# A change to a kernel

A Trainium2 kernel in raw Bass. Each change is traced through the code before it is run; then its result is given, and at the end why.

## The inputs

From the reference program:

~~~python
kernel_name = 'mk_metaformer_d4_conv_nhwc256_r2_9624d7'
~~~

The reference program's inputs, by name, type and shape:

~~~text
x: float32 [8, 32, 32, 128]
L0_conv_w1: float32 [128, 16]
L0_conv_b1: float32 [16]
L0_conv_w2: float32 [16, 128]
L0_conv_b2: float32 [128]
L0_conv_gamma: float32 [128]
L0_conv_beta: float32 [128]
L0_conv_moving_mean: float32 [128]
L0_conv_moving_var: float32 [128]
L0_ffn_gate_w: float32 [128, 8]
L0_ffn_gate_b: float32 [8]
L0_ffn_w1: float32 [8, 128, 512]
L0_ffn_b1: float32 [8, 512]
L0_ffn_w2: float32 [8, 512, 128]
L0_ffn_b2: float32 [8, 128]
L1_conv_W1: float32 [128, 32]
L1_conv_b1: float32 [32]
L1_conv_W2: float32 [32, 72]
L1_conv_b2: float32 [72]
L1_ffn_Wg: float32 [128, 8]
L1_ffn_bg: float32 [8]
L1_ffn_W1: float32 [8, 128, 512]
L1_ffn_b1: float32 [8, 512]
L1_ffn_W2: float32 [8, 512, 128]
L1_ffn_b2: float32 [8, 128]
L2_conv_base_weight: float32 [128, 128]
L2_conv_spline_weight: float32 [128, 128, 9]
L2_conv_spline_scaler: float32 [128, 128]
L2_conv_bn_base_gamma: float32 [128]
L2_conv_bn_base_beta: float32 [128]
L2_conv_bn_base_mean: float32 [128]
L2_conv_bn_base_var: float32 [128]
L2_conv_bn_spline_gamma: float32 [128]
L2_conv_bn_spline_beta: float32 [128]
L2_conv_bn_spline_mean: float32 [128]
L2_conv_bn_spline_var: float32 [128]
L2_ffn_gate_w: float32 [128, 8]
L2_ffn_gate_b: float32 [8]
L2_ffn_W1: float32 [8, 128, 256]
L2_ffn_b1: float32 [8, 256]
L2_ffn_W2: float32 [8, 256, 128]
L2_ffn_b2: float32 [8, 128]
L3_conv_W: float32 [128, 128]
L3_ffn_gate_w: float32 [128, 16]
L3_ffn_gate_b: float32 [16]
L3_ffn_w1: float32 [16, 128, 256]
L3_ffn_w2: float32 [16, 128, 256]
L3_ffn_w3: float32 [16, 256, 128]
~~~

## The kernel

This version passes the check below. Parts that the changes do not touch are left out, as marked.

~~~python
from contextlib import ExitStack
import numpy as np
import concourse.bass as bass
from concourse import mybir
ALU = mybir.AluOpType
ACT = mybir.ActivationFunctionType
AX = mybir.AxisListType
F32 = mybir.dt.float32
BF16 = mybir.dt.bfloat16
I32 = mybir.dt.int32
P = 128
C = 128
B, HH, WW = 8, 32, 32
IMG = HH * WW
N = B * IMG
NT = N // P
TPB = IMG // P
BANK = 512
ROW = C + 2
# ... lines 20 to 32 left out
        self.base = 0
class Chain:
    def __init__(self, eng, sem, before):
        self.eng, self.sem, self.before, self.n = eng, sem, before, 0
    def note(self, ins):
        self.n += 1
        ins.then_inc(self.sem.h, 1)
    def settle(self):
        self.eng.wait_ge(self.sem.h, self.before + self.n)
    def link(self, ins):
        self.note(ins)
        self.settle()
def past(i, k):
    return not isinstance(i, int) or i >= k
# ... lines 47 to 63 left out
def spelled_out(n, unroll, body):
    for i in range(n):
        body(i, i % unroll)
class Core:
    def __init__(self, nc, ctx, ins, out):
        self.nc, self.ctx, self.ins, self.out = nc, ctx, ins, out
        self.sems = {}
        def sb(name, shape, dt=F32):
            return ctx.enter_context(nc.sbuf_tensor(name, shape, dt))
        self.sb = sb
        self.x = sb("residual", [P, NT, C])
        self.ch = sb("channel_major", [P, B * 34 * 34])
        self.rows0 = sb("rows_first_choice", [P, NT, ROW])
        self.rows1 = sb("rows_second_choice", [P, NT, ROW])
        self.wts = sb("expert_weights", [P, 12288])
        self.ps = ctx.enter_context(nc.psum_tensor("psum", [P, 8, BANK], F32))
        self.xn = self.flat(self.rows0)[:, 0:N].rearrange("p (t c) -> p t c", c=C)
        self.mixed = self.flat(self.rows1)[:, 0:N]
        self.ident = sb("identity", [P, P])
# ... lines 83 to 94 left out
        self.stats = sb("bn_stats", [P, NT, 6])
        self.mean = sb("mean", [P, NT])
        self.var4 = sb("four_variances", [P, NT])
# ... lines 98 to 104 left out
    def flat(t):
        return t[:].rearrange("p t c -> p (t c)")
    def sem(self, name):
        if name not in self.sems:
            self.sems[name] = Sem(self.ctx.enter_context(self.nc.semaphore(name)))
        return self.sems[name]
# ... lines 111 to 163 left out
STAT_OPS = 6
def finish_stats(dve, k, ch, tiles=slice(0, NT)):
    mean, var4, spare = k.mean[:, tiles], k.var4[:, tiles], k.rstd[:, tiles]
    def col(j):
        return k.stats[:, tiles, j]
    ch.note(dve.tensor_tensor(mean, col(1), col(4), ALU.add))
    ch.note(dve.tensor_tensor(var4, col(1), col(4), ALU.subtract))
    ch.note(dve.tensor_tensor(spare, col(2), col(5), ALU.add))
    ch.settle()
    ch.note(dve.tensor_scalar(mean, mean, 0.5, None, ALU.mult))
    ch.link(dve.tensor_tensor(var4, var4, var4, ALU.mult))
    ch.link(dve.scalar_tensor_tensor(out=var4, in0=spare, scalar=4.0 / C, in1=var4, op0=ALU.mult, op1=ALU.add))
def norm_mixer(k, layer, spline=None):
# ... lines 177 to 181 left out
    s_back = [k.sem(f"rows_back{b}") for b in range(B)]
# ... lines 183 to 186 left out
    def when(name, n):
        return s[name].h, s[name].base + n
    with ExitStack() as ctx, nc.Block() as block:
# ... lines 190 to 245 left out
        def _(pe):
            if spline:
                spline.turn(pe)
            for b in range(B):
# ... lines 250 to 253 left out
                for t in range(TPB):
                    bank, at = 2 * (b % 2) + t // 4, (t % 4) * P
# ... lines 256 to 258 left out
        def _(act):
# ... lines 260 to 266 left out
            def normalise(b):
                for t in (b * TPB + j for j in by_scalar):
                    ins = act.activation(k.xn[:, t, :], k.x[:, t, :], ACT.Identity, scale=k.rstd[:, t:t + 1],
                                         bias=k.var4[:, t:t + 1])
                ins.then_inc(s["norm_rest"].h, 1)
# ... lines 272 to 304 left out
class Router:
    BANK_A, BANK_B = 6, 7
    def __init__(self, k, layer, ctx, mixed, mixed_ready, room=None, scalar_norm=False, halves=None, folded=None):
# ... lines 308 to 317 left out
        self.place_ops = 3 + 3 * K + 2 + (4 if f["capacity"] else 0)
# ... lines 319 to 324 left out
        def sb(name, shape, dt=F32):
            nonlocal taken
            size = int(np.prod(shape[1:]))
            if room is None or dt == BF16 or taken + size > room.shape[1]:
                return ctx.enter_context(nc.sbuf_tensor(f"{name}_{layer}", shape, dt))[:]
            view = room[:, taken:taken + size]
            taken += size
            view = view if dt == F32 else view.bitcast(dt)
            if len(shape) == 2:
                return view
            letters = "abc"[:len(shape) - 1]
            return view.rearrange(f"p ({' '.join(letters)}) -> p {' '.join(letters)}",
                                  **{x: n for x, n in zip(letters, shape[1:])})
# ... lines 338 to 356 left out
        self.ntf = sb("tiles", [P, E])
# ... lines 358 to 369 left out
    def when(self, name, n):
        return self.s[name].h, self.s[name].base + n
# ... lines 372 to 380 left out
    def load_gate(self, sp):
        gate_w, gate_b = ffn_inputs(self.k, self.layer)[:2]
        sp.dma_start(self.gw[:], gate_w).then_inc(self.s["gate_loaded"].h, 16)
        sp.dma_start(self.gb[:], gate_b.partition_broadcast(P)).then_inc(self.s["gate_loaded"].h, 16)
        sp.wait_ge(*self.when("gate_loaded", 32))
    def load_weights(self, sp):
        for dst, src in expert_weight_loads(self.k, self.layer):
            sp.dma_start(dst, src).then_inc(self.s["weights_loaded"].h, 16)
    def send_pad(self, sp, e):
        row = sp.value_load(self.padi[0:1, e:e + 1], min_val=0, max_val=self.E * REGION)
        sp.dma_start(self.k.dispatched[bass.ds(row, P), :], self.k.pad_rows[:]).then_inc(self.s["pads_sent"].h, 16)
    def load_table(self, sp, part):
        k, lo, hi = self.k, (0, self.first_tiles)[part], (self.first_tiles, self.T)[part]
        sp.wait_ge(*self.when("plan_ready", part + 1))
        for j, table in enumerate((k.tile_expert, k.tile_row)):
            sp.dma_start(table[0:1, lo:hi], self.plani[0:hi - lo, part, j:j + 1]).then_inc(self.s["table_loaded"].h, 16)
        sp.wait_ge(*self.when("table_loaded", 32 * (part + 1)))
    def turn_back(self, pe, b):
# ... lines 399 to 403 left out
        sem, n = self.mixed_ready(b)
        pe.wait_ge(sem.h, n)
        if b:
            pe.wait_ge(*self.when("place_step", (b - 1) * self.place_ops + 2))
        mixed = self.mixed(b)
        for t in range(TPB):
            bank, at = (self.BANK_A, self.BANK_B)[t // 4], (t % 4) * P
            ins = pe.transpose(self.k.ps[:, bank, at:at + P], mixed[:, t * P:(t + 1) * P], self.k.ident[:])
        ins.then_inc(self.s["mix_turned"].h, 1)
    def turn_rows(self, pe, b):
        pe.wait_ge(*self.when("rows_ready", b + 1))
        for t in range(TPB):
            bank, at = (self.BANK_A, self.BANK_B)[t // 4], (t % 4) * P
# ... lines 417 to 439 left out
        ch = Chain(dve, self.s["route_reset"], self.s["route_reset"].base)
# ... lines 441 to 455 left out
    def add_half(self, dve, b, h):
        k = self.k
        ch = Chain(dve, self.s["add_step"], self.s["add_step"].base + b * self.stat_ops + h * (1 + TPB // 2))
        dve.wait_ge(*self.mixed_ready(b, h))
        tiles = slice(b * TPB + h * TPB // 2, b * TPB + (h + 1) * TPB // 2)
# ... lines 461 to 465 left out
    def add(self, dve, b):
        if self.halves:
            ch = self.add_half(dve, b, 1)
            ch.settle()
            finish_stats(dve, self.k, ch, slice(b * TPB, (b + 1) * TPB))
            return
        k, tiles = self.k, slice(b * TPB, (b + 1) * TPB)
        ch = Chain(dve, self.s["add_step"], self.s["add_step"].base + b * self.stat_ops)
        if self.folded:
            dve.wait_ge(*self.when("sum_kept", b + 1))
        else:
            dve.wait_ge(*self.when("mix_turned", b + 1))
            xs = k.x[:, tiles, :].rearrange("p t c -> p (t c)")
            both = k.ps[:, self.BANK_A:self.BANK_B + 1, :].rearrange("p a n -> p (a n)")
            ch.link(dve.tensor_tensor(xs, xs, both, ALU.add))
        for t in range(b * TPB, (b + 1) * TPB):
            ch.note(dve.bn_stats(k.stats[:, t, :], k.x[:, t, :]))
        ch.settle()
        finish_stats(dve, k, ch, tiles)
        assert ch.n == self.stat_ops
    def norm(self, dve, b):
        k, tiles = self.k, slice(b * TPB, (b + 1) * TPB)
        dve.wait_ge(*self.when("route_root", b + 1))
        dve.reciprocal(k.rstd[:, tiles], k.rstd[:, tiles]).then_inc(self.s["route_rstd"].h, 1)
# ... lines 490 to 493 left out
        ins.then_inc(self.s["rows_ready"].h, 1)
        self.address(dve, b)
    def invert(self, dve, b):
        k, tiles = self.k, slice(b * TPB, (b + 1) * TPB)
        dve.wait_ge(*self.when("route_root", b + 1))
        dve.reciprocal(k.rstd[:, tiles], k.rstd[:, tiles]).then_inc(self.s["route_rstd"].h, 1)
        dve.wait_ge(*self.when("route_rstd", 2 * b + 1))
        dve.scalar_tensor_tensor(out=k.var4[:, tiles], in0=k.mean[:, tiles], scalar=-1.0, in1=k.rstd[:, tiles],
                                 op0=ALU.mult, op1=ALU.mult).then_inc(self.s["route_rstd"].h, 1)
        self.address(dve, b)
    def address(self, dve, b):
        k, tiles = self.k, slice(b * TPB, (b + 1) * TPB)
        for c in range(self.K):
            src = k.token_id1[:, tiles] if self.K == 1 else k.token_id[:, tiles, c]
            dve.tensor_copy(self.rows[c][:].bitcast(I32)[:, tiles, C], src)
    def choose(self, dve, b):
        k, E, K = self.k, self.E, self.K
        lg, lg2, oh, top, ex, msk = self.lg, self.lg2, self.oh, self.top, self.ex, self.msk
        ch = Chain(dve, self.s["choose_step"], self.s["choose_step"].base + b * self.choose_ops)
        def best_of(logits, c):
            best, tie = top[:, 2 * c, :], top[:, 2 * c + 1, :]
            ch.link(dve.tensor_reduce(best, logits, AX.X, ALU.max))
            ch.link(dve.tensor_tensor(oh[c][:], logits, self.over_e(best), ALU.is_equal))
            ch.link(dve.tensor_tensor(oh[c][:], oh[c][:], self.over_t(k.rank[:, 0:E]), ALU.mult))
            ch.link(dve.tensor_reduce(tie, oh[c][:], AX.X, ALU.max))
            ch.link(dve.tensor_tensor(oh[c][:], oh[c][:], self.over_e(tie), ALU.is_equal))
        dve.wait_ge(*self.when("logits_ready", b + 1))
        if b == 0:
            dve.wait_ge(*self.when("gate_loaded", 32))
        logits = k.ps[:, self.BANK_B, 0:TPB * E].rearrange("p (t e) -> p t e", e=E)
        ch.link(dve.tensor_tensor(lg[:], logits, self.over_t(self.gb[:]), ALU.add))
        best_of(lg[:], 0)
        if K == 2:
            ch.link(dve.scalar_tensor_tensor(out=lg2[:], in0=oh[0][:], scalar=-1e30, in1=lg[:],
                                             op0=ALU.mult, op1=ALU.add))
            best_of(lg2[:], 1)
            dve.tensor_tensor(msk[:, 0:TPB, :], oh[0][:], oh[1][:], ALU.add).then_inc(self.s["chosen"].h, 1)
            ch.note(dve.tensor_tensor(ex[:, :, E], top[:, 2, :], top[:, 0, :], ALU.subtract))
        else:
            dve.tensor_copy(msk[:, 0:TPB, :], oh[0][:]).then_inc(self.s["chosen"].h, 1)
        ch.note(dve.tensor_tensor(ex[:, :, 0:E], lg[:], self.over_e(top[:, 0, :]), ALU.subtract))
        assert ch.n == self.choose_ops, ch.n
    def place(self, dve, b):
        k, E, K, f = self.k, self.E, self.K, self.f
        oh, pos, tmp, exo, wsum = self.oh, self.pos, self.tmp, self.exo, self.wsum
        tiles = slice(b * TPB, (b + 1) * TPB)
        ch = Chain(dve, self.s["place_step"], self.s["place_step"].base + b * self.place_ops)
# ... lines 541 to 563 left out
        dve.tensor_copy(k.rows0[:, tiles, C + 1], w0).then_inc(self.s["slots_ready"].h, 1)
        if K == 2:
            dve.tensor_tensor(k.rows1[:, tiles, C + 1], w0, exo[:, :, E], ALU.mult).then_inc(self.s["slots_ready"].h, 1)
        assert ch.n == self.place_ops, ch.n
        if b == self.first_images - 1:
            self.plan_first(dve)
    def columns(self, ch, dve, part, n):
        here, jumps = self.seg_end[:, 0:n], self.seg_jump[:, 0:n]
        tile, row = self.planf[:, part, 0:1], self.planf[:, part, 1:2]
        mine = self.my_tile[:, part:part + 1]
        ch.note(dve.scalar_tensor_tensor(out=self.seg_tmp[:, 0, 0:n], in0=here, scalar=mine, in1=self.seg_step[:, 0:n],
                                         op0=ALU.is_le, op1=ALU.mult, accum_out=tile))
        ch.link(dve.scalar_tensor_tensor(out=self.seg_tmp[:, 1, 0:n], in0=here, scalar=mine, in1=jumps,
                                         op0=ALU.is_le, op1=ALU.mult, accum_out=row))
        ch.note(dve.tensor_scalar(tile, tile, float(self.E - 1), None, ALU.min))
        ch.link(dve.tensor_scalar(row, row, self.my_row[:, part:part + 1], float(self.E * REGION), ALU.add, ALU.min))
        dve.tensor_copy(self.plani[:, part, :], self.planf[:, part, :]).then_inc(self.s["plan_ready"].h, 1)
    def plan_first(self, dve):
        k, E = self.k, self.E
        whole = self.seg_len[:, 0:E]
        ch = Chain(dve, self.s["plan_step"], self.s["plan_step"].base)
        dve.wait_ge(*self.when("place_step", self.first_images * self.place_ops))
# ... lines 586 to 592 left out
    def plan_second(self, dve):
        k, E, n = self.k, self.E, 2 * self.E
        whole, start, jump = self.seg_len[:, 0:E], self.seg_start, self.seg_jump
        ch = Chain(dve, self.s["plan_step"], self.s["plan_step"].base + self.plan_ops)
        dve.wait_ge(*self.when("place_step", B * self.place_ops))
# ... lines 598 to 605 left out
        ch.link(dve.scalar_tensor_tensor(out=start[:, E:n], in0=whole, scalar=float(P), in1=start[:, 0:E], op0=ALU.mult,
                                         op1=ALU.add))
        ch.note(dve.tensor_tensor_scan(self.seg_end[:], self.seg_ones[:], self.seg_len[:], 0.0, ALU.mult, ALU.add))
        ch.link(dve.tensor_tensor(jump[:], start[:, 1:n + 1], start[:, 0:n], ALU.subtract))
        ch.link(dve.scalar_tensor_tensor(out=jump[:], in0=self.seg_len[:], scalar=float(-P), in1=jump[:], op0=ALU.mult,
                                         op1=ALU.add))
# ... lines 612 to 614 left out
    def fold_bank(b):
        return 2 + 2 * (b % 2)
    def keep_sum(self, act, b):
        k, tiles = self.k, slice(b * TPB, (b + 1) * TPB)
        act.wait_ge(*self.when("mix_turned", b + 1))
        bank = self.fold_bank(b)
        act.activation(k.x[:, tiles, :].rearrange("p t c -> p (t c)"),
                       k.ps[:, bank:bank + 2, :].rearrange("p a n -> p (a n)"), ACT.Copy).then_inc(self.s["sum_kept"].h, 1)
    def root(self, act, b):
        k, tiles = self.k, slice(b * TPB, (b + 1) * TPB)
# ... lines 625 to 637 stand in the diff
        if b:
            act.wait_ge(*self.when("logits_ready", b))
        act.activation(self.turned[:], k.ps[:, self.BANK_A:self.BANK_B + 1, :].rearrange("p a n -> p (a n)"),
                       ACT.Copy).then_inc(self.s["rows_kept"].h, 1)
        if self.K == 2:
            act.activation(k.rows1[:, tiles, 0:C], k.rows0[:, tiles, 0:C], ACT.Copy).then_inc(self.s["rows_copied"].h, 1)
    def exp(self, act, b):
        act.wait_ge(*self.when("choose_step", (b + 1) * self.choose_ops))
        if b:
            act.wait_ge(*self.when("slots_ready", self.K * b))
        act.activation(self.exo[:], self.ex[:], ACT.Exp).then_inc(self.s["exp_ready"].h, 1)
    def send_tile(self, pool, b, t):
        for c in range(self.K):
            pool.indirect_dma_start(
                out=self.k.dispatched,
                out_offset=bass.IndirectOffsetOnAxis(ap=self.slot[:, b % 2, c, t:t + 1], axis=0),
                in_=self.rows[c][:, b * TPB + t, :],
                in_offset=None).then_inc(self.s[("even_sent", "odd_sent")[b % 2]].h, 16)
    def slots_known(self, pool, b):
        K = self.K
# ... lines 658 to 669 left out
    def tensor_between(self, pe, b, n, after):
        for step, part in zip(after, (self.turn_back, self.turn_rows, self.gate, self.rank)):
            if b and n == step:
                part(pe, b - 1)
    def vector_between(self, dve, b, n, after):
        for step, part in zip(after, (self.add, self.norm, self.choose, self.place)):
            if b and n == step:
                part(dve, b - 1)
    def scalar_between(self, act, b, n, after):
        for step, part in zip(after, (self.root, self.keep_rows, self.exp)):
            if b and n == step:
                part(act, b - 1)
    def done(self):
        E, K = self.E, self.K
        self.k.advance(mix_turned=0 if self.halves else B, sum_kept=B if self.folded else 0, add_step=B * self.stat_ops, route_root=B,
                       route_rstd=2 * B if self.scalar_norm else B, rows_ready=B, rows_turned=B,
                       rows_kept=B, rows_copied=B if K == 2 else 0, gate_loaded=32, logits_ready=B,
                       choose_step=B * self.choose_ops, chosen=B, exp_ready=B, ranked=B,
                       place_step=B * self.place_ops, slots_ready=K * B, even_sent=8 * NT * K, odd_sent=8 * NT * K, pads_ready=1, pads_sent=16 * E,
                       plan_step=self.plan_ops, route_reset=self.reset_ops, plan_ready=2, table_loaded=64)
def expert_weight_loads(k, layer):
# ... lines 691 to 693 left out
    first, second = expert_weight_views(k, layer)
# ... lines 695 to 701 left out
def expert_weight_views(k, layer):
# ... lines 703 to 705 left out
    first = k.wts[:, 0:E * wide].rearrange("p (e f) -> p e f", e=E)
# ... lines 707 to 715 left out
class Experts:
    PSX, PSH, PSY = 0, 2, 4
    HB = 4
    def __init__(self, k, layer, ctx, route, load_next=None):
        nc, f = k.nc, FFN[layer]
        self.load_next = load_next
        self.k, self.layer, self.f, self.route, self.tail = k, layer, f, route, TAILS[layer]
# ... lines 723 to 728 left out
        self.first, self.second = expert_weight_views(k, layer)
# ... lines 730 to 733 left out
        self.s = {n: k.sem(n) for n in names}
        self.s_row = [k.sem(f"slot_rows{r}") for r in range(RING)]
        self.s_out = [k.sem(f"results_sent{r}") for r in range(RING)]
# ... lines 737 to 739 left out
        def room(rows, a, n):
            at = taken[rows]
# ... lines 742 to 750 left out
        if self.b2 is not None:
            self.b2rows, self.wb = room(0, E, C), room(0, 4, C)
            self.bcol = ctx.enter_context(nc.sbuf_tensor(f"bias_columns_{layer}", [P, E * J], F32))
    def when(self, name, n):
        return self.s[name].h, self.s[name].base + n
# ... lines 756 to 759 left out
    def weights_here(self, eng):
        sem = self.k.sem("weights_loaded")
        eng.wait_ge(sem.h, sem.base + self.loads)
    def tiles(self, eng, step):
# ... lines 764 to 780 left out
    def sync(self, sp):
        k, route = self.k, self.route
        def load(t, u):
# ... lines 784 to 786 left out
            sp.dma_start(self.rt[:, u, :], k.dispatched[bass.ds(row, P), :]).then_inc(self.s_row[u].h, 16)
# ... lines 788 to 819 left out
    def tensor(self, pe):
        k, f, route, s_row = self.k, self.f, self.route, self.s_row
        def turn_rows(t, u):
            pe.wait_ge(s_row[u].h, s_row[u].base + (t - u) * (16 // RING) + 16)
            pe.transpose(k.ps[:, self.PSX + u % 2, 0:P], self.rt[:, u, 0:C], k.ident[:]).then_inc(self.s["x_turned"].h, 1)
# ... lines 825 to 842 left out
        back, rows, gate, rank = self.tail["pe"]
        def step(t, u, last):
            at = t if isinstance(t, int) else -1
# ... lines 846 to 867 left out
    def scalar(self, act):
        k, f, route = self.k, self.f, self.route
        def copy_weights(t, u):
# ... lines 871 to 873 left out
            act.activation(self.wc[:, u % 2, :], self.first[:, bass.ds(e, 1), :].rearrange("p a f -> p (a f)"),
                           ACT.Copy).then_inc(self.s["w_copied"].h, 1)
        def activate(t, u):
# ... lines 877 to 887 left out
            for j in range(self.J):
                cols = slice(j * P, (j + 1) * P)
                ins = act.activation(self.hs[:, u % self.HB, cols], k.ps[:, self.PSH + u % 2, cols], f["act"],
                                     bias=self.bcol[:, bass.ds(e * self.J + j, 1)])
            ins.then_inc(self.s["act_ready"].h, 1)
            act.activation(self.wb[:, u % 4, :], self.b2rows[:, bass.ds(e, 1), :].rearrange("p a c -> p (a c)"), ACT.Copy,
                           scale=self.rt[:, u, C + 1:C + 2]).then_inc(self.s["bias_weighted"].h, 1)
        root, keep, exp = self.tail["act"]
        def step(t, u, last):
            at = t if isinstance(t, int) else -1
# ... lines 898 to 919 left out
    def vector(self, dve):
        k, f, route = self.k, self.f, self.route
# ... lines 922 to 937 left out
        def scale(t, u):
# ... lines 939 to 963 left out
        add, norm, choose, place, plan = self.tail["dve"]
        def step(t, u, last):
            at = t if isinstance(t, int) else -1
# ... lines 967 to 997 left out
    def gpsimd(self, pool):
        k, route, T = self.k, self.route, self.T
        last = pool.to_reg(N * self.K - 1)
# ... lines 1001 to 1031 left out
def mixer_fractal(k):
# ... lines 1033 to 1037 left out
    def when(name, n):
        return s[name].h, s[name].base + n
# ... lines 1040 to 1045 left out
    with ExitStack() as ctx, nc.Block() as block:
        def sb(name, shape, dt=F32):
            return ctx.enter_context(nc.sbuf_tensor(name, shape, dt))
# ... lines 1049 to 1081 left out
        def place_of(b, t):
            return k.ps[:, Router.fold_bank(b) + t // 4, (t % 4) * P:(t % 4 + 1) * P]
# ... lines 1084 to 1099 left out
        route = Router(k, 0, ctx, None, None, room=w[:, 8192:10024], scalar_norm=True, folded=fold_late)
# ... lines 1101 to 1345 left out
def mixer_involution(k, load_next):
    nc, i = k.nc, k.ins
    RED = i["L1_conv_W1"].shape[1]
    TAPS = 9
    GROUPS = i["L1_conv_W2"].shape[1] // TAPS
    GC = C // GROUPS
    PER = 2 * TAPS
# ... lines 1353 to 1356 left out
    PREP = 1 + 5 + 8 + 3 + 1
    def when(name, n):
        return s[name].h, s[name].base + n
    ch4 = k.ch[:].rearrange("p (b h w) -> p b h w", b=B, h=34)
    with ExitStack() as ctx, nc.Block() as block:
        def sb(name, shape, dt=F32):
            return ctx.enter_context(nc.sbuf_tensor(name, shape, dt))
# ... lines 1364 to 1379 left out
        route = Router(k, 1, ctx, mixed, lambda b: (s["inv_stored"], s["inv_stored"].base + 2 * (b + 1)))
# ... lines 1381 to 1461 left out
        def _(act):
            act.wait_ge(*when("inv_loaded", loads))
            def bias(b, half):
# ... lines 1465 to 1474 left out
                act.activation(hid_b[2 * RED:3 * RED, half, :], rest[2 * RED:3 * RED, :], ACT.Copy).then_inc(s["inv_part"].h, 1)
            def store(b, half):
                act.wait_ge(*when("inv_sum", b * PER + (half + 1) * TAPS))
                act.activation(mixed(b)[:, half * BANK:(half + 1) * BANK], k.ps[:, 4 + half, :],
                               ACT.Copy).then_inc(s["inv_stored"].h, 1)
# ... lines 1480 to 1494 left out
        def _(dve):
# ... lines 1496 to 1516 left out
            dve.wait_ge(*when("inv_prep", PREP))
# ... lines 1518 to 1532 left out
            for b in range(B):
                for n in range(PER):
                    half, tap = n // TAPS, n % TAPS
                    dve.wait_ge(*when("inv_kernel", b * PER + n + 1))
                    if b * PER + n >= 4:
                        dve.wait_ge(*when("inv_sum", b * PER + n - 3))
# ... lines 1539 to 1550 left out
class SplineWeights:
# ... lines 1552 to 1554 left out
    BANK = 4
    def __init__(self, k, ctx):
# ... lines 1557 to 1559 left out
        def sb(name, shape, dt=F32):
            return ctx.enter_context(nc.sbuf_tensor(name, shape, dt))
        self.base_w = sb("base_w", [P, C])
        late = k.flat(k.rows1)[:, 6 * TPB * ROW:]
# ... lines 1564 to 1572 left out
        self.s = {n: k.sem(n) for n in ("spl_loaded", "spl_const", "spl_step", "spl_root", "spl_combined", "spl_wturned",
                                        "spl_ranged")}
    def when(self, name, n):
        return self.s[name].h, self.s[name].base + n
    def load(self, sp):
        i, sem = self.k.ins, self.s["spl_loaded"]
        load_columns(sp, sem, self.vec, [i[f"L2_conv_bn_{a}_{b}"] for a in ("base", "spline")
                                         for b in ("gamma", "beta", "mean", "var")])
        sp.dma_start(self.base_w[:], i["L2_conv_base_weight"]).then_inc(sem.h, 16)
        sp.dma_start(self.spw[:], i["L2_conv_spline_weight"]).then_inc(sem.h, 16)
        sp.dma_start(self.scl[:], i["L2_conv_spline_scaler"]).then_inc(sem.h, 16)
# ... lines 1584 to 1590 left out
        ch = Chain(dve, self.s["spl_step"], self.s["spl_step"].base)
# ... lines 1592 to 1600 left out
        ch.note(dve.scalar_tensor_tensor(out=combined[:, 1:TERMS, :].rearrange("p t c -> p c t"), in0=spw[:, :, 5:8],
                                         scalar=-2.0, in1=spw[:, :, 1:4], op0=ALU.mult, op1=ALU.add))
        ch.settle()
        ch.note(dve.tensor_reduce(combined[:, 0, :], slopes, AX.X, ALU.add))
        ch.note(dve.scalar_tensor_tensor(out=junk.rearrange("p (c t) -> p c t", t=KN), in0=spw[:], scalar=1.0,
                                         in1=self.at_zero[:].unsqueeze(1).to_broadcast([P, C, KN]), op0=ALU.mult,
                                         op1=ALU.mult, accum_out=level[:, 0:1]))
# ... lines 1608 to 1614 left out
        ch.note(dve.scalar_tensor_tensor(out=level[:, 0:1], in0=level[:, 0:1], scalar=bn[:, 1, 1:2], in1=bn[:, 1, 2:3],
                                         op0=ALU.mult, op1=ALU.add))
# ... lines 1617 to 1619 left out
    def roots(self, act):
        act.wait_ge(*self.when("spl_loaded", 16 * 11))
        for j in range(2):
            act.activation(self.bn[:, j, 0:1], self.vec[:, 4 * j + 3:4 * j + 4], ACT.Sqrt,
                           bias=self.k.eps3).then_inc(self.s["spl_root"].h, 1)
    def turn(self, pe):
        pe.wait_ge(*self.when("spl_combined", 1))
        for t in range(self.TERMS):
            ins = pe.transpose(self.k.ps[:, self.BANK, t * P:(t + 1) * P], self.combined[:, t, :], self.k.ident[:])
        ins.then_inc(self.s["spl_wturned"].h, 1)
# ... lines 1630 to 1633 left out
def mixer_spline(k, weights):
# ... lines 1635 to 1638 left out
    s = {n: k.sem(n) for n in names}
    def when(name, n):
        return s[name].h, s[name].base + n
    with ExitStack() as ctx, nc.Block() as block:
        def sb(name, shape, dt=F32):
            return ctx.enter_context(nc.sbuf_tensor(name, shape, dt))
# ... lines 1645 to 1649 left out
        route = Router(k, 2, ctx, lambda b: k.ch[:, b * IMG:(b + 1) * IMG],
                       lambda b: (s["spl_mixed"], s["spl_mixed"].base + b + 1))
# ... lines 1652 to 1665 left out
        def _(dve):
# ... lines 1667 to 1691 left out
            for b in range(B):
                if b:
# ... lines 1694 to 1696 left out
                    route.choose(dve, b - 1)
                add_base(b)
                if b:
                    route.place(dve, b - 1)
            ex.vector(dve)
        @block.scalar
        def _(act):
            act.wait_ge(s["spl_v"].h, s["spl_v"].base + k.spline_pre)
            act.wait_ge(*weights.when("spl_wturned", 1))
            for t in range(TERMS):
                act.activation(spt[:, t, :], k.ps[:, weights.BANK, t * P:(t + 1) * P], ACT.Identity,
                               scale=rng[:, 2:3]).then_inc(s["spl_wcopied"].h, 1)
            for b in range(B):
                if b:
                    route.root(act, b - 1)
# ... lines 1712 to 1714 left out
                act.activation(silu[:, b % 2, :], k.ps[:, 0:2, :].rearrange("p a n -> p (a n)"), ACT.Silu, scale=bn[:, 0, 1:2],
                               bias=bn[:, 0, 2:3]).then_inc(s["spl_silu"].h, 1)
                if b:
                    route.keep_rows(act, b - 1)
                    route.exp(act, b - 1)
            ex.scalar(act)
        @block.tensor
        def _(pe):
            pe.wait_ge(*when("spl_wcopied", TERMS))
            pe.matmul(k.ps[:, 0, 0:1], spt[:, 0, :], rng[:, 0:1], start=True, stop=True).then_inc(s["spl_shift"].h, 1)
            def half(b, h):
                return k.ch[:, b * IMG + h * BANK:b * IMG + (h + 1) * BANK]
            def mix(b):
# ... lines 1728 to 1738 left out
                for j in range(BENDS):
                    pe.wait_ge(*when("spl_basis", BENDS * b + j + 1))
                    for h in range(2):
                        ins = pe.matmul(k.ps[:, 2 + 2 * (b % 2) + h, :], spt[:, 1 + j, :],
                                        basis(b)[:, j, h * BANK:(h + 1) * BANK], start=False, stop=(j == BENDS - 1))
                ins.then_inc(s["spl_used"].h, 1)
            for b in range(B):
                if b:
                    route.turn_back(pe, b - 1)
                mix(b)
                if b:
                    route.turn_rows(pe, b - 1)
                    route.gate(pe, b - 1)
                    route.rank(pe, b - 1)
            ex.tensor(pe)
    ex.done()
# ... lines 1755 to 1789 stand in the diff
        def _(pool):
            route.send_most(pool)
# ... lines 1792 to 1881 stand in the diff
                          xft[:, b * IMG + h * BANK:b * IMG + (h + 1) * BANK], start=True, stop=True).then_inc(s["att_sim"].h, 1)
# ... lines 1883 to 1902 stand in the diff
def finish(k):
    nc = k.nc
    s_add, s_out = k.sem("last_added"), k.sem("stored")
    src = k.returned[:].rearrange("(t p k) c -> p t (k c)", p=P, k=2)
    dst = k.out.rearrange("b h w c -> (b h w) c").rearrange("(t p) c -> p t c", p=P)
    with ExitStack() as ctx, nc.Block() as block:
        buf = [k.flat(k.rows0)[:, 0:4 * TPB * 2 * C].rearrange("p (b t c) -> p b t c", b=4, t=TPB),
               k.flat(k.rows1)[:, 0:4 * TPB * 2 * C].rearrange("p (b t c) -> p b t c", b=4, t=TPB)]
        s_each = [k.sem(f"rows_back{b}") for b in range(B)]
        @block.sync
        def _(sp):
            for b in range(B):
                sp.dma_start(buf[b // 4][:, b % 4], src[:, b * TPB:(b + 1) * TPB, :]).then_inc(s_each[b].h, 16)
# ... lines 1916 to 1926 left out
                    dve.wait_ge(s_add.h, 2 * b + c + 1)
def build(nc, ins, out):
    with ExitStack() as ctx:
        k = Core(nc, ctx, ins, out)
        constants(k)
        norm_mixer(k, 0)
        mixer_fractal(k)
        norm_mixer(k, 1)
        with ExitStack() as spline_ctx:
            weights = SplineWeights(k, spline_ctx)
# ... lines 1937 to 1943 stand in the diff
         "L0_conv_w1", "L0_conv_b1", "L0_conv_w2", "L0_conv_b2", "L0_conv_gamma", "L0_conv_beta",
         "L0_conv_moving_mean", "L0_conv_moving_var",
         "L0_ffn_gate_w", "L0_ffn_gate_b", "L0_ffn_w1", "L0_ffn_b1", "L0_ffn_w2", "L0_ffn_b2",
         "L1_conv_W1", "L1_conv_b1", "L1_conv_W2", "L1_conv_b2",
         "L1_ffn_Wg", "L1_ffn_bg", "L1_ffn_W1", "L1_ffn_b1", "L1_ffn_W2", "L1_ffn_b2",
         "L2_conv_base_weight", "L2_conv_spline_weight", "L2_conv_spline_scaler",
         "L2_conv_bn_base_gamma", "L2_conv_bn_base_beta", "L2_conv_bn_base_mean", "L2_conv_bn_base_var",
         "L2_conv_bn_spline_gamma", "L2_conv_bn_spline_beta", "L2_conv_bn_spline_mean", "L2_conv_bn_spline_var",
         "L2_ffn_gate_w", "L2_ffn_gate_b", "L2_ffn_W1", "L2_ffn_b1", "L2_ffn_W2", "L2_ffn_b2",
         "L3_conv_W", "L3_ffn_gate_w", "L3_ffn_gate_b", "L3_ffn_w1", "L3_ffn_w2", "L3_ffn_w3"]
# ... lines 1954 to 1957 left out
    arrays, ins = {}, {}
# ... lines 1959 to 1961 left out
        ins[name] = nc.dram_tensor(f"in_{name}", a.shape, F32, kind="ExternalInput").ap()
# ... lines 1963 to 1966 left out
~~~

## The check

Each version is built for the chip and then run in the instruction-level simulator with its race detector on. The run must end, and the outputs must be finite and agree with the reference within bounds. A version can fail by a data race, a semaphore race, a deadlock, NaN or inf, wrong values, a read of memory that it has not written, or a refusal by the build. The simulator fills memory that was never written with NaN and refuses most reads of bytes that still belong to an earlier tile. The race detector takes semaphore waits and drains, with what follows from them, as order. Queue order serves between TensorE's matmuls and transposes, except in the row-tile case below; on another engine it does not order a compute instruction's write after an earlier compute instruction's read, whatever the distance. It also counts as data races, when nothing orders them, two engines on one PSUM bank and 32-partition quadrant, reads included; two matmuls from different row tiles of one tiling mode into one bank and quadrant; and two Pool instructions in which different Q7 cores both read or both write the same 16 partitions, the cores being counted from each operand's start partition. A wait on an engine's compute instruction covers its earlier compute instructions. Most reads of SBUF or PSUM bytes last written under another tensor's name are refused, padding included.

## Change 1, to the kernel above

~~~diff
--- before.py
+++ after.py
@@ -625,13 +625,15 @@
         act.wait_ge(*self.when("add_step", (b + 1) * self.stat_ops))
         act.activation(k.rstd[:, tiles], k.var4[:, tiles], ACT.Sqrt, bias=k.eps5,
                        scale=0.25).then_inc(self.s["route_root"].h, 1)
-    def normalise(self, act, b):
+    def normalise(self, act, b, part=None):
         k = self.k
         act.wait_ge(*self.when("route_rstd", 2 * b + 2))
-        for t in range(b * TPB, (b + 1) * TPB):
+        first, last = (0, TPB) if part is None else (part * TPB // 2, (part + 1) * TPB // 2)
+        for t in range(b * TPB + first, b * TPB + last):
             ins = act.activation(k.rows0[:, t, 0:C], k.x[:, t, :], ACT.Identity, scale=k.rstd[:, t:t + 1],
                                  bias=k.var4[:, t:t + 1])
-        ins.then_inc(self.s["rows_ready"].h, 1)
+        if last == TPB:
+            ins.then_inc(self.s["rows_ready"].h, 1)
     def keep_rows(self, act, b):
         k, tiles = self.k, slice(b * TPB, (b + 1) * TPB)
         act.wait_ge(*self.when("rows_turned", b + 1))
@@ -1755,35 +1757,52 @@
     route.done()
 def mixer_attention(k):
     nc, i = k.nc, k.ins
-    names = ("att_loaded", "att_sq", "att_norm", "att_root", "att_unit", "att_turned", "att_copied", "att_value",
-             "att_vcopied", "att_vsq", "att_sim", "att_relu", "att_square", "att_y")
+    names = ("att_loaded", "att_step", "att_root", "att_scale", "att_unit", "att_turned", "att_copied", "att_value",
+             "att_vcopied", "att_sim", "att_relu", "att_square", "att_y")
     s = {n: k.sem(n) for n in names}
+    s_back = [k.sem(f"rows_back{b}") for b in range(B)]
     def when(name, n):
         return s[name].h, s[name].base + n
     xft = k.ch[:, 0:N]
     KEYS = TPB
     PER = 2 * KEYS
     STEPS = B * PER
+    ADDS = 2
+    PREP = ADDS + TPB + STAT_OPS + 5
+    ROOMS = 6
+    RINGS = 4
+    HALF = TPB // 2
     with ExitStack() as ctx, nc.Block() as block:
         def sb(name, shape, dt=F32):
             return ctx.enter_context(nc.sbuf_tensor(name, shape, dt))
         w = sb("att_w", [P, C])
-        ssq = sb("att_norms", [P, NT])
+        scales = sb("att_scales", [P, 4, NT])
         val = k.flat(k.rows1).rearrange("p (b n) -> p b n", b=B)[:, :, 0:IMG]
-        route = Router(k, 3, ctx, None, lambda b, h: when("att_y", b * PER + (h + 1) * KEYS),
+        size = TPB * 2 * C
+        back = [k.wts[:, b % ROOMS * size:(b % ROOMS + 1) * size].rearrange("p (t c) -> p t c", t=TPB) for b in range(B)]
+        src = k.returned[0:N * 2, :].rearrange("(t p k) c -> p t (k c)", p=P, k=2)
+        route = Router(k, 3, ctx, None, lambda b, h: when("att_y", b * PER + (h + 1) * KEYS), scalar_norm=True,
                        halves=lambda h: k.ps[:, 4 + h, :])
         ex = Experts(k, 3, ctx, route)
-        work = sb("att_work", [P, 4, BANK])
-        rel = work[:, 0:3, :]
-        late = k.flat(k.rows0)[:, 7 * TPB * ROW:7 * TPB * ROW + 2 * BANK]
-        r2 = [work[:, 3, :], late[:, 0:BANK], late[:, BANK:2 * BANK]]
-        unused0, unused1 = (work[:, a:a + 2, :].rearrange("p a (t c) -> p (a t) c", c=C) for a in (0, 2))
+        work = sb("att_work", [P, 2, BANK])
+        r2 = [work[:, 0, :], work[:, 1, :], k.ch[:, N:N + BANK], k.ch[:, N + BANK:N + 2 * BANK]]
+        def both_banks():
+            return k.ps[:, Router.BANK_A:Router.BANK_B + 1, :].rearrange("p a n -> p (a n)")
+        def place_of(t):
+            return k.ps[:, (Router.BANK_A, Router.BANK_B)[t // 4], (t % 4) * P:(t % 4 + 1) * P]
         @block.sync
         def _(sp):
+            def load_back(b):
+                sp.dma_start(back[b], src[:, b * TPB:(b + 1) * TPB, :]).then_inc(s_back[b].h, 16)
+            for b in range(ROOMS):
+                load_back(b)
             sp.dma_start(w[:], i["L3_conv_W"]).then_inc(s["att_loaded"].h, 16)
-            sp.wait_ge(*when("att_loaded", 16))
+            route.load_gate(sp)
+            for b in range(ROOMS, B):
+                sp.wait_ge(*when("att_step", (b - ROOMS) * PREP + ADDS))
+                load_back(b)
             ex.sync_early(sp)
-            route.load_gate(sp)
+            sp.wait_ge(*when("att_step", (B - 1) * PREP + ADDS))
             route.load_weights(sp)
             ex.sync(sp)
         @block.gpsimd
@@ -1792,90 +1811,143 @@
             ex.gpsimd(pool)
         @block.scalar
         def _(act):
-            def norms(b):
-                for t in range(b * TPB, (b + 1) * TPB, 2):
-                    ins = act.activation(unused0[:, t // 2 % 8, :], k.xn[:, t, :], ACT.Square, accum_out=ssq[:, t:t + 1])
-                ins.then_inc(s["att_sq"].h, 1)
             def root(b):
-                v = ssq[:, b * TPB:(b + 1) * TPB]
-                act.wait_ge(*when("att_norm", 2 * b + 1))
+                v = scales[:, 0:2, b * TPB:(b + 1) * TPB]
+                act.wait_ge(*when("att_step", (b + 1) * PREP))
                 act.activation(v, v, ACT.Sqrt).then_inc(s["att_root"].h, 1)
-            def values(b, u):
+            def unit(b, h):
+                act.wait_ge(*when("att_scale", 2 * (b + 1)))
+                for t in range(b * TPB + h * HALF, b * TPB + (h + 1) * HALF):
+                    ins = act.activation(k.rows0[:, t, 0:C], k.x[:, t, :], ACT.Identity, scale=scales[:, 0, t:t + 1],
+                                         bias=scales[:, 2, t:t + 1])
+                ins.then_inc(s["att_unit"].h, 1)
+            def keep_unit(b):
+                act.wait_ge(*when("att_turned", b + 1))
+                act.activation(xft[:, b * IMG:(b + 1) * IMG], both_banks(), ACT.Copy).then_inc(s["att_copied"].h, 1)
+            def keep_values(b, h):
                 act.wait_ge(*when("att_value", b + 1))
-                act.activation(val[:, b, :], k.ps[:, 4 + 2 * u:6 + 2 * u, :].rearrange("p a n -> p (a n)"),
-                               ACT.Copy).then_inc(s["att_vcopied"].h, 1)
-                act.wait_ge(*when("att_turned", b + 1))
-                act.activation(xft[:, b * IMG:(b + 1) * IMG], k.ps[:, 2 * u:2 * u + 2, :].rearrange("p a n -> p (a n)"),
-                               ACT.Copy).then_inc(s["att_copied"].h, 1)
-            norms(0)
-            for b in range(B):
-                if b + 1 < B:
-                    norms(b + 1)
-                root(b)
-                if b:
-                    values(b - 1, (b - 1) % 2)
-            values(B - 1, 1)
+                for t in range(h * HALF, (h + 1) * HALF):
+                    ins = act.activation(val[:, b, t * C:(t + 1) * C], place_of(t), ACT.Copy,
+                                         scale=scales[:, 1, b * TPB + t:b * TPB + t + 1])
+                ins.then_inc(s["att_vcopied"].h, 1)
+            root(0)
+            unit(0, 0)
+            unit(0, 1)
+            root(1)
+            keep_unit(0)
+            unit(1, 0)
+            unit(1, 1)
+            keep_values(0, 0)
+            keep_values(0, 1)
             for g in range(STEPS):
+                b, n = g // PER, g % PER
                 act.wait_ge(*when("att_sim", g + 1))
-                if g >= 3:
-                    act.wait_ge(*when("att_square", g - 2))
-                act.activation(rel[:, g % 3, :], k.ps[:, g % 4, :], ACT.Relu).then_inc(s["att_relu"].h, 1)
-                route.scalar_between(act, g // PER, g % PER, (4, 9, 12))
+                if g >= RINGS:
+                    act.wait_ge(*when("att_y", g - RINGS + 1))
+                act.activation(r2[g % RINGS], k.ps[:, g % 4, :], ACT.Relu).then_inc(s["att_relu"].h, 1)
+                if b == 0 and n == 2:
+                    keep_unit(1)
+                if b + 1 < B and n in ((1, 2) if b else (4, 5)):
+                    keep_values(b + 1, n - (1 if b else 4))
+                if b:
+                    if n == 3:
+                        route.root(act, b - 1)
+                    if n in (4, 5):
+                        route.normalise(act, b - 1, n - 4)
+                    if n == 7:
+                        route.keep_rows(act, b - 1)
+                if b + 2 < B and n == 8:
+                    root(b + 2)
+                if b and n == 11:
+                    route.exp(act, b - 1)
+                if b + 2 < B:
+                    if n in (12, 13):
+                        unit(b + 2, n - 12)
+                    if n == 15:
+                        keep_unit(b + 2)
             ex.scalar(act)
         @block.vector
         def _(dve):
-            def norms(b):
-                for t in range(b * TPB + 1, (b + 1) * TPB, 2):
-                    ins = dve.scalar_tensor_tensor(out=unused1[:, t // 2 % 8, :], in0=k.xn[:, t, :], scalar=1.0,
-                                                   in1=k.xn[:, t, :], op0=ALU.mult, op1=ALU.mult,
-                                                   accum_out=ssq[:, t:t + 1])
-                ins.then_inc(s["att_vsq"].h, 1)
-            norms(0)
-            for b in range(B):
-                v = ssq[:, b * TPB:(b + 1) * TPB]
-                dve.wait_ge(*when("att_sq", b + 1))
-                dve.wait_ge(*when("att_vsq", b + 1))
-                dve.tensor_scalar(v, v, 1e-12, None, ALU.max).then_inc(s["att_norm"].h, 1)
-                if b + 1 < B:
-                    norms(b + 1)
+            def take(b):
+                ch = Chain(dve, s["att_step"], s["att_step"].base + b * PREP)
+                tiles = slice(b * TPB, (b + 1) * TPB)
+                dve.wait_ge(s_back[b].h, s_back[b].base + 16)
+                for c in range(ADDS):
+                    ch.link(dve.tensor_tensor(k.x[:, tiles, :], k.x[:, tiles, :], back[b][:, :, c * C:(c + 1) * C], ALU.add))
+                return ch
+            def statistics(b, ch):
+                for t in range(b * TPB, (b + 1) * TPB):
+                    ch.note(dve.bn_stats(k.stats[:, t, :], k.x[:, t, :]))
+                ch.settle()
+            def lengths(b, ch):
+                tiles = slice(b * TPB, (b + 1) * TPB)
+                var4, a, q, e, e12 = k.var4[:, tiles], *(scales[:, j, tiles] for j in range(4))
+                finish_stats(dve, k, ch, tiles)
+                ch.note(dve.tensor_scalar(e12, var4, 0.25e-12, 1e-18, ALU.mult, ALU.add))
+                ch.note(dve.tensor_scalar(e, var4, 0.25, 1e-6, ALU.mult, ALU.add))
+                ch.settle()
+                ch.note(dve.scalar_tensor_tensor(out=a, in0=var4, scalar=C / 4.0, in1=e12, op0=ALU.mult, op1=ALU.max))
+                ch.note(dve.reciprocal(e, e))
+                ch.settle()
+                ch.note(dve.tensor_tensor(q, a, e, ALU.mult))
+                assert ch.n == PREP
+            def shift(b):
+                tiles = slice(b * TPB, (b + 1) * TPB)
+                ch = Chain(dve, s["att_scale"], s["att_scale"].base + 2 * b)
                 dve.wait_ge(*when("att_root", b + 1))
-                dve.reciprocal(v, v).then_inc(s["att_norm"].h, 1)
-                dve.wait_ge(*when("att_norm", 2 * b + 2))
-                for t in range(b * TPB, (b + 1) * TPB):
-                    ins = dve.tensor_scalar(k.xn[:, t, :], k.xn[:, t, :], ssq[:, t:t + 1], None, ALU.mult)
-                ins.then_inc(s["att_unit"].h, 1)
+                ch.link(dve.reciprocal(scales[:, 0, tiles], scales[:, 0, tiles]))
+                ch.note(dve.scalar_tensor_tensor(out=scales[:, 2, tiles], in0=k.mean[:, tiles], scalar=-1.0,
+                                                 in1=scales[:, 0, tiles], op0=ALU.mult, op1=ALU.mult))
+            for b in range(2):
+                ch = take(b)
+                statistics(b, ch)
+                lengths(b, ch)
+                shift(b)
             route.reset(dve)
             for g in range(STEPS):
                 b, n = g // PER, g % PER
                 dve.wait_ge(*when("att_relu", g + 1))
-                if g >= 3:
-                    dve.wait_ge(*when("att_y", g - 2))
-                dve.tensor_tensor(r2[g % 3], rel[:, g % 3, :], rel[:, g % 3, :], ALU.mult).then_inc(s["att_square"].h, 1)
-                if n == 10:
+                dve.tensor_tensor(r2[g % RINGS], r2[g % RINGS], r2[g % RINGS], ALU.mult).then_inc(s["att_square"].h, 1)
+                if b and n == 1:
+                    route.add(dve, b - 1)
+                if b and n == 3:
+                    route.invert(dve, b - 1)
+                if b + 2 < B:
+                    if n == 4:
+                        ch = take(b + 2)
+                    if n == 5:
+                        statistics(b + 2, ch)
+                    if n == 6:
+                        lengths(b + 2, ch)
+                if b and n == 9:
+                    route.choose(dve, b - 1)
+                if b + 2 < B and n == 10:
+                    shift(b + 2)
+                if n == 11:
                     route.add_half(dve, b, 0)
-                route.vector_between(dve, b, n, (2, 5, 11, 14))
+                if b and n == 12:
+                    route.place(dve, b - 1)
             ex.vector(dve)
         @block.tensor
         def _(pe):
-            pe.wait_ge(*when("att_loaded", 16))
-            def values(b, u):
-                if past(b, 2):
-                    pe.wait_ge(*when("att_copied", b - 1))
+            def turn(b):
+                pe.wait_ge(*when("att_unit", 2 * (b + 1)))
+                if b:
+                    pe.wait_ge(*when("att_vcopied", 2 * b))
+                if b >= 3:
+                    pe.wait_ge(*route.when("place_step", (b - 3) * route.place_ops + 2))
                 for t in range(TPB):
-                    bank, at = 4 + 2 * u + t // 4, (t % 4) * P
-                    ins = pe.matmul(k.ps[:, bank, at:at + P], xft[:, bass.ds(b * IMG + t * P, P)], w[:],
-                                    start=True, stop=True)
+                    ins = pe.transpose(place_of(t), k.rows0[:, b * TPB + t, 0:C], k.ident[:])
+                ins.then_inc(s["att_turned"].h, 1)
+            def values(b):
+                pe.wait_ge(*when("att_copied", b + 1))
+                for t in range(TPB):
+                    ins = pe.matmul(place_of(t), xft[:, b * IMG + t * P:b * IMG + (t + 1) * P], w[:], start=True, stop=True)
                 ins.then_inc(s["att_value"].h, 1)
-                pe.wait_ge(*when("att_unit", b + 1))
-                for t in range(TPB):
-                    bank, at = 2 * u + t // 4, (t % 4) * P
-                    ins = pe.transpose(k.ps[:, bank, at:at + P],
-                                       k.xn[:, bass.ds(b * TPB + t, 1), :].rearrange("p a c -> p (a c)"), k.ident[:])
-                ins.then_inc(s["att_turned"].h, 1)
-            spelled_out(B, 2, values)
-            pe.wait_ge(*when("att_copied", B))
             def sim(g):
                 b, h, j = g // PER, g % PER // KEYS, g % KEYS
+                if g % PER == 0:
+                    pe.wait_ge(*when("att_copied", b + 1))
                 if g >= 4:
                     pe.wait_ge(*when("att_relu", g - 3))
                 pe.matmul(k.ps[:, g % 4, :], xft[:, b * IMG + j * P:b * IMG + (j + 1) * P],
@@ -1883,20 +1955,34 @@
             def gather(g):
                 b, h, j = g // PER, g % PER // KEYS, g % KEYS
                 pe.wait_ge(*when("att_square", g + 1))
+                if g % PER == 0:
+                    pe.wait_ge(*when("att_vcopied", 2 * (b + 1)))
                 if j == 0 and b:
                     pe.wait_ge(*route.half_added(b - 1, h))
                 for t in range(TPB // 2):
-                    ins = pe.matmul(k.ps[:, 4 + h, t * P:(t + 1) * P], r2[g % 3][:, t * P:(t + 1) * P],
+                    ins = pe.matmul(k.ps[:, 4 + h, t * P:(t + 1) * P], r2[g % RINGS][:, t * P:(t + 1) * P],
                                     val[:, b, j * P:(j + 1) * P], start=(j == 0 and t == 0), stop=(j == KEYS - 1),
                                     skip_group_check=True)
                 ins.then_inc(s["att_y"].h, 1)
+            pe.wait_ge(*when("att_loaded", 16))
+            turn(0)
+            values(0)
             for g in range(3):
                 sim(g)
             for g in range(STEPS):
+                b, n = g // PER, g % PER
                 if g + 3 < STEPS:
                     sim(g + 3)
                 gather(g)
-                route.tensor_between(pe, g // PER, g % PER, (1, 7, 9, 12))
+                if b == 0 and n == 1:
+                    turn(1)
+                if b + 1 < B and n == (0 if b else 3):
+                    values(b + 1)
+                if b and n == 6 and b + 1 < B:
+                    pe.wait_ge(*when("att_vcopied", 2 * (b + 2)))
+                route.tensor_between(pe, b, n, (0, 6, 8, 11))
+                if b + 2 < B and n == 14:
+                    turn(b + 2)
             ex.tensor(pe)
     ex.done()
     route.done()
@@ -1937,7 +2023,6 @@
             mixer_involution(k, weights.load)
             norm_mixer(k, 2, weights)
             mixer_spline(k, weights)
-        norm_mixer(k, 3)
         mixer_attention(k)
         finish(k)
 NAMES = ["x",
~~~

### Trace

1. The hunks in order.
- `normalise` gains `part`; `rows_ready` rises only after the second half.
- The attention setup gets new names (`att_step`, `att_scale`), `s_back` on `rows_back{b}`, `scales` [P,4,64], `back` in `k.wts` (6 rooms of 2048), a 4-deep `r2` (2 in `work`, 2 in `k.ch[:, N:]`) and `scalar_norm=True`.
- Sync loads `returned` into `back`, and the expert weights come later.
- Scalar has root, unit, keep_unit and keep_values in slots of a 16-step loop.
- Vector has take, statistics, lengths and shift, with squares done in place.
- Tensor turns and values through banks 6 and 7.
- `build` drops `norm_mixer(k, 3)`.

2. Space and counts. `back`: size = 8*2*128 = 2048 and 6*2048 = 12288, exactly `wts`. `r2[3]` ends at 8192+1024 = 9216, below 8*34*34 = 9248. PREP = 2+8+6+5 = 21. `take` gives 2, `statistics` 8, `finish_stats` 3+1+1+1 = 6, `lengths` e12, e, a, reciprocal, q = 5. The assert holds.

3. Do the formulas match a LayerNorm followed by an L2 unit? var4 is 4 times the variance. a = max(C*var, 1e-12(var+1e-6)), q = a/(var+1e-6). After Sqrt, q is the length of the normalised row, and 1/sqrt(a) with shift -mean/sqrt(a) gives the unit row. Values are unit rows times W, scaled by q. This is algebraically right. The reference's epsilon is not printed; for variances near 1 it hardly matters.

4. Vector hazards. `shift` overwrites e in `scales[:, 2]` after waiting `att_root`, which waited `(b+1)*PREP`, after q. The act read of `scales[:, 1]` in `keep_values` follows its own Sqrt through `att_root` -> `att_scale` -> unit. Ordered.

5. Ring `r2`. Relu g waits `att_y` g-3, so gather g-4 is done; g=4 waits 1. The square waits `att_relu`, and the gather waits `att_square`. Sim g waits `att_relu` g-3 for bank g%4. Closed.

6. Banks 6 and 7, b=0: turn(0), keep_unit(0), values(0) after `att_copied` 1, keep_values(0). Turn(1) at n=1 waits `att_vcopied` 2; keep_unit(1) at act n=2; values(1) at n=3 waits `att_copied` 2; copied at n=4, 5. Turn(2) at n=14 waits `att_vcopied` 4 and `att_unit` 6.

7. Middle, b=3: values(4) at n=0 waits `att_copied` 5 (act, b=2, n=15); keep_values(4) at n=1, 2. At n=6 tensor waits `att_vcopied` 10, then turn_rows(2). Gate runs at 8, choose at 9, rank at 11, place(2) at 12. Turn(5) at n=14 waits `place_step` (5-3)*place_ops+2, the reads of place(2). Last, b=7: turn_rows(6) has no explicit wait, but gather at g=112 waited `att_vcopied` 16. Ordered in all three.

8. Deadlock? Act normalise at n=4 waits `route_rstd` from dve n=3, whose needs are relu n=3 and root at act n=3. Rows_ready at act n=5, turn_rows at PE n=6, keep_rows at act n=7, gate at PE n=8, choose at dve n=9, exp at act n=11, place at dve n=12. For image b+2: lengths at dve n=6, root at act n=8, shift at dve n=10, unit at act n=12 and 13, turn at PE n=14, keep_unit at act n=15. Each wait looks back in the chain. Sim for image b+1, issued at n=13, needs `att_copied` b+2, earlier by at least 11 steps. No cycle in the printed part. The tail inside `ex.scalar` and `ex.vector` for a `scalar_norm` route is left out, though layer 0 already uses that mode.

9. `rows1`: val[b] covers exactly tiles b (8*130 = 1040). `address(b-1)` runs at dve n=3 after relu 16b+3, which waited `att_y` 16b, so gathers of b-1 are over. Closed. `normalise` split: the second part's increment covers the first, since a wait on an engine's compute instruction covers its earlier compute instructions.

10. Reuse of `wts`: load 6 waits 0*21+2 and load 7 waits 21+2, so rooms 0 and 1 have been read. `load_weights` waits 7*21+2, after take(7) (dve b=5, n=4). Good.

11. Who advances the base of `rows_back{b}`? The semaphores are never reset in printed code: each user in the mixers, `Router` and `Experts` waits on `base` plus a count, and `k.advance(...)` in the done functions raises the base. `k.sem(name)` returns the same `Sem` object each time. Increments go through `.h` and do not alter `base`. The new code adds 16 to each (`then_inc(s_back[b].h, 16)`) and waits `s_back[b].base + 16`.

12. The whole of the new `mixer_attention` is printed. It ends with `ex.done()` and `route.done()`. `route.done()` lists its names, and `rows_back` is not among them. The `att_` semaphores are used once and need no advance, but `rows_back{b}` is used again in `finish`: `s_each = [k.sem(f"rows_back{b}") ...]`, with `sp.dma_start(buf[...]).then_inc(s_each[b].h, 16)`. The removed `norm_mixer(k, 3)` was the former third user, and its bookkeeping went with it.

13. Could `ex.done()` advance it? Its body is left out. It runs in layer 0 before the first load back, so an advance of 16 there would have broken the passing version's waits. Could earlier code count absolutely instead of advancing? Then attention's `base + 16` would be met by the layer 1 load, and `take` would read `back` before its DMA. Either convention leaves one early wait.

14. With advancing, say base is V on entry. Attention brings the value to V+16, base stays V. In `finish` the vector's wait (in left-out lines, presumably `base + 16`) asks V+16, true at once. The vector then reads `buf` in `rows0`/`rows1` while the load is in flight. The Trainium skill's DMA page says data has landed only when the full increment has arrived; here this load's 16 is not awaited. The bytes are in `rows0`, written before, so no NaN from unwritten memory; the fault is a DMA write and a vector read with no order.

15. Weighing. Attention itself is ordered wherever its lines are printed. The stale base of `rows_back{b}` is certain on every schedule. The older increments are ordered before the wait, so an unordered memory access is the likely first report, with wrong values as its effect. Forecast: a data race in `finish`.

Verdict before the run: it fails with a data race (chance of passing: 10 in 100).

### Result

The version failed with a data race.

~~~text
RaceCondition: Single-core race (core 0)
READ(rows_first_choice) without proper synchronization with prior op WRITE(rows_first_choice) that updates rows_back0 to 64, but this READ only waited on rows_back0 >= 48. The prior op is SDMA packets on HWDGE queue of SP (qSPDynamicHW) engines 0,1,2,3,4,5,6,7,8,9,10,11,12,13,14,15 (#627 on engine 0).
Prior Instruction I-49128 :  SP DMACopy out=[dt.float32@rows_first_choice_set:[[8320, 128], [256, 8], [1, 256]]] in=[dt.float32@returned_set:[[256, 128], [32768, 8], [1, 256]]] queue=qSPDynamicHW mode=Copy oob_is_err=True cce_op=AluOpType.bypass single_packet=False ant_dge_precooked=True  update:S[rows_back0]+=16
Current Instruction I-49156 : DVE TensorTensor wait:S[rows_back0]>=48 out=[dt.float32@residual_set:[[8192, 128], [1, 1024]]] in=[dt.float32@residual_set:[[8192, 128], [1, 1024]], dt.float32@rows_first_choice_set:[[8320, 128], [256, 8], [1, 128]]] op=AluOpType.add  update:S[last_added]++1
~~~

## Trying a fix

Step 14 found this fault: the vector read in `finish` waited for `rows_back0` at 48, a count that attention's load already supplies, while the SP load into `rows_first_choice` brings it to 64. The repair must raise all eight bases by 16 after attention.

~~~diff
--- before.py
+++ after.py
@@ -1987,4 +1987,6 @@
     ex.done()
     route.done()
+    for sem in s_back:
+        sem.base += 16
 def finish(k):
     nc = k.nc
~~~

`k.sem` returns the same `Sem` object to `finish`, so its base becomes 48 and its wait likely becomes 64, the full count of its own load. The raise stands after the attention block, whose waits keep the old base. All eight semaphores are covered. The simulator got as far as `finish` without reporting another race; the remaining risk is wrong values, chiefly from the normalisation constants, which the race would have hidden. Chance of passing: 87 in 100.

The patched version passed the check.

The pass bears out that each base was 16 short; the version was not run on a chip. The patch cures the fault by making the `finish` wait count its own load, adds no wait and gives up no part of the change. The forecast's "likely becomes 64" guessed at a left-out line. Agreement within bounds does not identify the reference's epsilon.

## Why change 1 failed

A wait on a load's own semaphore orders a read after that load only if its count cannot be reached without the load's full increment; the message applies this rule with "only waited on". Before the change each phase's addition was likely matched by a base advance in the left-out lines of `norm_mixer`, and that bookkeeping was lost with `norm_mixer(k, 3)`. A run on a chip could go wrong too: the add could take stale rows (not run).

The trace in hindsight. The forecast was right, and for the real cause. Steps 12 and 14 decided it, and both hold. Step 9 is inexact in one harmless point: `[:, :, 0:IMG]` makes `val[b]` the first 1024 of the 1040 floats of tiles b, not all of them.

Three points of the argument on the bases rested on left-out lines: that `ex.done()` does not advance these semaphores (step 13), that bases are advanced rather than counted absolutely (step 13), and that `finish` waits for `base + 16` (step 14, "presumably"). The counts in the message and the pass of the patched version fit all three. The trace named no second fault, and the patched version showed none under this check.

To carry over. A user that waits for a recorded base plus its own count on a never-reset semaphore needs that base to hold all that earlier phases added. Whenever a phase that raises such a semaphore is added, removed or rewritten, check that the base is raised by the same amount before the next user computes its wait.
